# A change to a kernel

A Trainium2 kernel in raw Bass. Each change is traced through the code before it is run; then its result is given, and at the end why.

## The inputs

From the reference program:

~~~python
kernel_name = 'mk_seq_preln_d1_jaxref_r2_58f5d5'
~~~

The reference program's inputs, by name, type and shape:

~~~text
L0_attn_hidden_states: float32 [4, 1024, 1024]
L0_attn_Wq: float32 [1024, 1024]
L0_attn_bq: float32 [1024]
L0_attn_Wk: float32 [1024, 1024]
L0_attn_bk: float32 [1024]
L0_attn_Wv: float32 [1024, 1024]
L0_attn_bv: float32 [1024]
L0_ffn_weight: float32 [1024, 1024]
L0_ffn_scale_weight: float32 [1024]
L0_ffn_bias: float32 [1024]
~~~

## The kernel

This version passes the check below. Parts that the changes do not touch are left out, as marked.

~~~python
from contextlib import ExitStack
import concourse.bass as bass
from concourse import mybir
F32 = mybir.dt.float32
F32R = mybir.dt.float32r
U32 = mybir.dt.uint32
U16 = mybir.dt.uint16
ALU = mybir.AluOpType
ACT = mybir.ActivationFunctionType
AX = mybir.AxisListType
P = 128
BATCH, SEQ, HID, HEADS = 4, 1024, 1024, 16
HD = HID // HEADS
PAIRS = HEADS // 2
KC = HID // P
# ... lines 16 to 22 left out
SLICES = 3 * PAIRS
BUFS = SLICES // 2
# ... lines 25 to 40 left out
def build(nc, rows_in, cols_in, wstream, bq, bk, bv, scale_ffn, bias_ffn, out):
# ... lines 42 to 48 left out
    with ExitStack() as ctx:
        FIRST = TILES // 2
        def sb(name, shape, dt=F32):
            return ctx.enter_context(nc.sbuf_tensor(name, shape, dt))
        def sem(name):
            return ctx.enter_context(nc.semaphore(name))
        xT_hi, xT_lo = sb("xT_hi", [P, KC, SEQ], F32R), sb("xT_lo", [P, KC, SEQ], F32R)
        q_store = sb("q_store", [P, PAIRS, SEQ])
        w_raw = [sb(f"w_raw{b}", [P, KC * P]) for b in range(2)]
        w_hi = [sb(f"w_hi{b}", [P, KC * P], F32R) for b in range(2)]
        w_lo = [sb(f"w_lo{b}", [P, KC * P], F32R) for b in range(2)]
        q_sq = sb("q_sq", [P, SEQ // 2])
        qT_hi, qT_lo = sb("qT_hi", [P, SEQ], F32R), sb("qT_lo", [P, SEQ], F32R)
        kT_hi, kT_lo = sb("kT_hi", [P, SEQ], F32R), sb("kT_lo", [P, SEQ], F32R)
        vT = sb("vT", [P, (TILES + 1) * P])
        v_parts = q_sq[:, 0:3 * P].bitcast(U16).rearrange("p (s x) -> p s x", s=2)
        v_turned = sb("v_turned", [P, 3, 2, 3 * P], U16)
        v_nat = sb("v_nat", [P, TILES + 1, 2, HD + 1])
        probs = sb("probs", [P, SEQ + P])
        p_parts, p_turned = (sb(name, [P, 2 * (SEQ + P)], U16) for name in ("p_parts", "p_turned"))
        pT = [sb(f"pT{b}", [P, SEQ]) for b in range(2)]
        pT_g = sb("pT_g", [P, SEQ + P])
        q_nat, qT_cur = pT[0][:, :].rearrange("p (t d) -> p t d", d=P), pT[1]
        x_buf, x_norm = sb("x_buf", [P, 2, HID]), sb("x_norm", [P, 2, HID])
        ident = sb("ident", [P, P])
        bq_c, bk_c, bv_c = sb("bq_c", [P, PAIRS]), sb("bk_c", [P, PAIRS]), sb("bv_c", [P, PAIRS])
        bias_b = sb("bias_b", [P, HID])
        BLOCK = 32
        stat_cols, stat_turned = bias_b[:, 0:BLOCK], bias_b[:, BLOCK:2 * BLOCK]
        ln_stats, ln_mv = sb("ln_stats", [P, TILES, 2, 6]), sb("ln_mv", [P, TILES, 2])
        ln_var, ln_bits = sb("ln_var", [P, TILES]), sb("ln_bits", [P, TILES], U32)
        ln_rstd, ln_sq, ln_less = (sb(name, [P, TILES]) for name in ("ln_rstd", "ln_sq", "ln_less"))
        ln_minus_half = sb("ln_minus_half", [P, TILES])
        first_sum, first_neg, first_sq = (sb(name, [P, TILES - FIRST]) for name in ("first_sum", "first_neg", "first_sq"))
        zero_c = sb("zero_c", [P, 1])
        norms = sb("norms", [P, TILES, HEADS])
        norm_rows = x_norm[0:HALF_HEADS, :, :]
        mean_b, rstd_b = x_norm[:, 0, :], x_norm[:, 1, :]
        top_val = sb("top_val", [HALF_HEADS, 8])
        top_idx = sb("top_idx", [HALF_HEADS, TOPK], U32)
        idx_f = sb("idx_f", [HALF_HEADS, TOPK])
        idx_eq, idx_dup = sb("idx_eq", [HALF_HEADS, 2, TOPK - 2]), sb("idx_dup", [HALF_HEADS, 2])
        idx_row, idx_dst, idx_skip = (sb(name, [HALF_HEADS, TOPK]) for name in ("idx_row", "idx_dst", "idx_skip"))
        idx_out = sb("idx_out", [HALF_HEADS, 2, TOPK], U32)
        row_base, batch_base = sb("row_base", [HALF_HEADS, 2]), sb("batch_base", [P, 1])
        idx_cols = sb("idx_cols", [P, 2, PAIRS], U32)
        q_sel = sb("q_sel", [P, PAIRS, HD])
        q_pad = sb("q_pad", [P, P])
        gq_hi, gq_lo = sb("gq_hi", [P, P], F32R), sb("gq_lo", [P, P], F32R)
        neg_max = sb("neg_max", [P, 4 * EVENTS])
        row_inv = sb("row_inv", [P, 4 * EVENTS])
        ctx_out = sb("ctx_out", [P, 2, 2, 2, HD])
        g_ctx = q_sel
        lin_c, lin_h = q_store[:, 0:2, :], q_store[:, 2:4, :]
        lin_hb, lin_o = q_store[:, 4:6, :], q_store[:, 6:8, :]
        xlT_hi, xlT_lo = [kT_hi, qT_hi], [kT_lo, qT_lo]
        ahead_x = [x_buf[:, 0, :], x_norm[:, 0, :]]
        ahead_c = bias_b[:, :]
        ahead_hb = [w_raw[b][:, :] for b in range(AHEAD)]
        proj = ctx.enter_context(nc.psum_tensor("proj", [P, 2, 512], F32))
        score = ctx.enter_context(nc.psum_tensor("score", [P, 1024], F32))
        turn = ctx.enter_context(nc.psum_tensor("turn", [P, 1024], F32))
        pv = ctx.enter_context(nc.psum_tensor("pv", [P, 512], F32))
        misc = ctx.enter_context(nc.psum_tensor("misc", [P, 512], F32))
        score_of = [score, turn, score, turn]
        const_in = sem("const_in"); bias_in = sem("bias_in"); ident_zero = sem("ident_zero"); ident_set = sem("ident_set")
        base_set = sem("base_set"); pad_zero = sem("pad_zero"); edge_zero = sem("edge_zero")
        raw_in = [sem(f"raw_in{b}") for b in range(2)]
        raw_first = [sem(f"raw_first{b}") for b in range(2)]
        w_hi_set = sem("w_hi_set")
        w_split = [sem(f"w_split{b}") for b in range(2)]
        first_in = [sem(f"first_in{b}") for b in range(4)]
        rows_loaded = [sem(f"rows_loaded{b}") for b in range(2)]
        last_rows_loaded = [sem(f"last_rows_loaded{b}") for b in range(2)]
        rows_seen = sem("rows_seen"); sums_set = sem("sums_set"); neg_set = sem("neg_set"); squares_set = sem("squares_set"); stat_copied = sem("stat_copied"); stat_set = sem("stat_set"); stat_out = sem("stat_out"); stat_in = sem("stat_in")
        col_in = sem("col_in"); last_col_in = sem("last_col_in"); col_centred = sem("col_centred"); col_scaled = sem("col_scaled")
        ln_step = sem("ln_step"); xn_set = sem("xn_set")
        x_turned = sem("x_turned")
        xT_hi_set = sem("xT_hi_set"); xT_set = sem("xT_set")
        lin_in = [sem(f"lin_in{b}") for b in range(2)]
        lin_first = [sem(f"lin_first{b}") for b in range(2)]
        ln_set = sem("ln_set"); lin_turned = sem("lin_turned"); lin_hi_set = sem("lin_hi_set"); lin_set = sem("lin_set")
        proj_done = [sem(f"proj_done{h}") for h in range(2)]
        proj_free = [sem(f"proj_free{h}") for h in range(2)]
        qT_set = [sem(f"qT_set{h}") for h in range(2)]
        q_turned = [sem(f"q_turned{h}") for h in range(2)]
        q_nat_set = [sem(f"q_nat_set{h}") for h in range(2)]
        q_squared = [sem(f"q_squared{h}") for h in range(2)]
        q_stored = [sem(f"q_stored{h}") for h in range(2)]
        norm_set = sem("norm_set"); norm_turned = sem("norm_turned"); norm_rows_set = sem("norm_rows_set")
        top_step = sem("top_step"); idx_set = sem("idx_set"); idx_dma = sem("idx_dma"); idx_cols_in = sem("idx_cols_in")
        sel_in = [sem(f"sel_in{half}") for half in range(2)]
        qh_set = sem("qh_set"); q_split = sem("q_split")
        k_hi_set = [sem(f"k_hi_set{h}") for h in range(2)]
        scored = sem("scored"); max_set = sem("max_set"); exp_set = sem("exp_set")
        p_parted = sem("p_parted"); p_moved = [sem(f"p_moved{h}") for h in range(2)]; pT_set = sem("pT_set")
        v_parted = sem("v_parted"); v_moved = sem("v_moved"); v_set = sem("v_set")
        m_turned = sem("m_turned"); m_hi_set = sem("m_hi_set"); m_set = sem("m_set")
        pad_set = sem("pad_set")
        pv_done = sem("pv_done")
        pv_free = sem("pv_free")
        inv_set = sem("inv_set")
        ctx_stored = [sem(f"ctx_stored{b}") for b in range(2)]
        scattered = sem("scattered")
        h_set = sem("h_set"); hb_set = sem("hb_set"); lin_done = [sem(f"lin_done{h}") for h in range(2)]
        o_set = sem("o_set")
        ahead_in = [sem(f"ahead_in{b}") for b in range(AHEAD)]
        ahead_h_set = sem("ahead_h_set"); ahead_hb_set = sem("ahead_hb_set"); ahead_norm_set = sem("ahead_norm_set")
        ahead_turned = sem("ahead_turned"); ahead_hi_set = sem("ahead_hi_set"); ahead_split = sem("ahead_split")
        ahead_done = [sem(f"ahead_done{b}") for b in range(AHEAD)]
        ahead_out = [sem(f"ahead_out{b}") for b in range(AHEAD)]
        ahead_stored = sem("ahead_stored")
        o_stored = [sem(f"o_stored{b}") for b in range(2)]
        def window(i):
            lo, hi = max(0, i * BLK - BLK // 2), min(SEQ, (i + 1) * BLK + BLK // 2)
            return lo, hi, lo - (i * BLK - BLK // 2)
        def groups(s):
            if s == 0:
                return [(0, 64, 256), (1, 0, 256)]
            if s == STEPS - 1:
                return [(0, 0, 256), (1, 0, 192)]
            return [(None, 0, 256)]
        def tile_tokens(j):
            return max(0, P * j - 64), min(SEQ, P * j + 64)
        V_PIECES = 3
        V_NEEDS = (1, 2, 3, 3)
        def half_words(s, h):
            return slice(h * HALF, h * HALF + HALF + (P if s == STEPS and h == 1 else 0))
        def pT_of(s):
            return pT_g if s == STEPS else pT[s % 2]
        BANK_USES = (SLICES + 1, SLICES - 1)
        def seat_q(i, half):
            return (1 - i, half) if i < 2 else (half, i)
        def seat(what, j, half):
            if isinstance(j, int) and j == 0:
                return (0 if what == "v" else 1), PAIRS + half
            if isinstance(j, int) and j == PAIRS - 1:
                if what == "v":
                    return 0, 3 * PAIRS - 2 + half
                return ((1, 3 * PAIRS - 2), (0, 3 * PAIRS))[half]
            return half, 2 * j + PAIRS + (0 if what == "v" else 1)
# ... lines 190 to 201 left out
        def apart(eng):
            eng.sem_inc(passed, 1)
        block = ctx.enter_context(nc.Block())
        @block.sync
        def _(sp):
# ... lines 207 to 296 left out
                        spread_scale(n)
                store_ctx(n, hp, 1)
                turn_p(n, hp, STEPS)
                store_ctx(n, hp, 2)
                if hp == HALF_PAIRS - 2 and following:
                    save_stats(n)
                if hp == HALF_PAIRS - 1 and not following:
                    load_ahead()
                if hp == HALF_PAIRS + 1 and not following:
                    load_bias()
                if last:
                    store_ctx(n, hp, STEPS - 1)
            def batch(n, following):
                sp.wait_ge(xT_set, n * X_COUNT + X_COUNT)
                apart(sp)
                for i in range(PAIRS):
                    for h in range(2):
                        sp.wait_ge(q_nat_set[h], n * PAIRS + i + 1)
                        sp.dma_start(q_tiles[:, 4 * h:4 * h + 4, i * P:i * P + P],
                                     q_nat[:, 4 * h:4 * h + 4, :]).then_inc(q_stored[h], 16)
                    if following and i == 0:
                        load_rows(n, 0)
                    if following and i == PAIRS // 2:
                        load_rows(n, 1)
                for k in range(V_PIECES):
                    turn_v(n, 0, k)
                for hp in range(PAIRS):
                    stores(n, hp, following)
            for b in range(2):
                sp.dma_start(w_raw[b][:, :], wstream[b]).then_inc(raw_first[b], 16)
            with sp.Fori(0, BATCH - 1) as n:
                batch(n, True)
            batch(BATCH - 1, False)
            def load_pair(j):
                for b in range(2):
                    sp.wait_ge(h_set, 2 * j + b + 1)
                    apart(sp)
                    load_x(2 * j + 2 + b, b)
            EARLY = (BATCH - 1) * TILES - AHEAD
            for b in range(AHEAD):
                sp.wait_ge(ahead_out[b], 2)
                sp.dma_start(out_tiles[b], ahead_hb[b]).then_inc(ahead_stored, 16)
            with sp.Fori(0, EARLY // 2 - 1) as j:
                load_pair(j)
            sp.wait_ge(scattered, 16 * BATCH * PAIRS)
            with sp.Fori(EARLY // 2 - 1, REST // 2 - 1) as j:
                load_pair(j)
            for b in range(2):
                sp.wait_ge(o_stored[b], 16 + 16 * REST // 2)
            sp.wait_ge(ahead_stored, 16 * AHEAD)
        @block.gpsimd
        def _(pool):
            for b in range(2):
                pool.sem_inc(w_split[b], 1)
                pool.sem_inc(ctx_stored[b], 16)
            pool.memset(ident[:, :], 0.0).then_inc(ident_zero, 1)
            pool.wait_ge(ident_zero, 1)
            pool.affine_select(out=ident[:, :], in_=ident[:, :], compare_op=ALU.not_equal, fill=1.0, base=0,
                               pattern=[[-1, P]], channel_multiplier=1).then_inc(ident_set, 1)
            pool.iota(row_base[:, :], [[HALF_HEADS, 2]], base=0, channel_multiplier=1,
                      allow_small_or_imprecise_dtypes=True).then_inc(base_set, 1)
            pool.memset(q_pad[:, :], 0.0).then_inc(pad_zero, 1)
            def split(n, i, b, count, bank=None, done=None):
                if isinstance(count, int) and count == 0:
                    pool.wait_ge(raw_first[b], 16)
                else:
                    pool.wait_ge(raw_in[b], 16 * count)
                if bank is not None:
                    pool.wait_ge(proj_done[bank], done)
                apart(pool)
                pool.tensor_copy(w_hi[b][:, :], w_raw[b][:, :]).then_inc(w_hi_set, 1)
                pool.wait_ge(w_hi_set, n * SLICES + i + 1)
                pool.tensor_tensor(w_lo[b][:, :], w_raw[b][:, :], w_hi[b][:, :].bitcast(F32),
                                   ALU.subtract).then_inc(w_split[b], 1)
            def load_slice(n, i, count):
                b = i % 2
                pool.wait_ge(w_split[b], count + 2)
                apart(pool)
                pool.dma_start(w_raw[b][:, :], wstream[(i + 2) % SLICES]).then_inc(raw_in[b], 16)
            def load_rows(n, j):
                for b in range(2):
                    pool.wait_ge(rows_seen, n * TILES + 2 * j + b - 1)
                    apart(pool)
                    pool.dma_start(x_buf[:, b, :], rows_in[n * TILES + 2 * j + b + TILES]).then_inc(last_rows_loaded[b], 16)
            def load_column(n, k):
                pool.wait_ge(q_split, n * PAIRS + k + 1)
                apart(pool)
                if k > 0:
                    pool.wait_ge(col_in, n * (16 * (KC - 1)) + 16 * k)
                    apart(pool)
                pool.dma_start(q_store[:, k, :], cols_in[n * KC + k + KC]).then_inc(col_in, 16)
            def load_last_column(n, following):
                if following:
                    pool.wait_ge(rows_seen, n * TILES + TILES)
                    apart(pool)
                pool.dma_start(x_buf[:, 1, :], cols_in[n * KC + 2 * KC - 1]).then_inc(last_col_in, 16)
            def load_x(t, b):
                pool.dma_start(x_buf[:, b, :], rows_in[t + AHEAD]).then_inc(lin_first[b], 16)
                pool.dma_start(lin_c[:, b, :], ctx_tiles[:, t + AHEAD, :]).then_inc(lin_first[b], 16)
            def load_first():
                pool.wait_ge(scattered, 16 * (BATCH - 1) * PAIRS)
                pool.wait_ge(xT_set, ROUNDS * X_COUNT)
                pool.wait_ge(ahead_turned, 1)
                load_x(0, 0)
                load_x(1, 1)
            def split_query(n, i):
# ... lines 403 to 408 stand in the diff
                    bank, number = seat_q(PAIRS - 2 + (what == "k"), 1)
                else:
                    bank, number = seat(what, j - 1, 1)
                split(n, i, int(what == "k"), n * BUFS + PAIRS // 2 + j, bank, n * BANK_USES[bank] + number + 1)
                if load:
                    load_slice(n, i, n * BUFS + PAIRS // 2 + j)
            def split_next(n, i):
                b = i % 2
                if i < 2:
                    bank, number = seat("vk"[b], PAIRS - 1, 1)
                    split(n, SLICES + i, b, n * BUFS + BUFS + i // 2, bank, n * BANK_USES[bank] + number + 1)
                    load_slice(n, i, n * BUFS + BUFS)
                else:
                    bank, number = seat_q(i - 2, 1)
                    split(n, SLICES + i, b, n * BUFS + BUFS + i // 2, bank,
                          n * BANK_USES[bank] + BANK_USES[bank] + number + 1)
                    load_slice(n, i, n * BUFS + BUFS + i // 2)
            def store_rows(n, half):
                pool.wait_ge(idx_set, n * 4 + 2 * half + 2)
                apart(pool)
                rows = idx_dram[n].rearrange("(g h s) -> h g s", g=2, s=TOPK)
                pool.dma_start(rows[half * HALF_HEADS:(half + 1) * HALF_HEADS], idx_out[:, :, :]).then_inc(idx_dma, 16)
            def load_columns(n, half):
                pool.wait_ge(idx_dma, n * 32 + 16 * half + 16)
                apart(pool)
                rows = idx_dram[n].rearrange("(g e r s) -> r s g e", g=2, r=2, s=TOPK)
                pairs = slice(half * HALF_PAIRS, (half + 1) * HALF_PAIRS)
                for g in range(2):
                    for r in range(2):
                        pool.dma_start(idx_cols[r * TOPK:r * TOPK + TOPK, g, pairs], rows[r, :, g, pairs],
                                       allow_slow_non_contiguous=True).then_inc(idx_cols_in, 16)
            def gather(n, half):
                pool.wait_ge(idx_cols_in, n * 128 + 64 * half + 64)
                if half == 0:
                    for h in range(2):
                        pool.wait_ge(q_stored[h], n * (16 * PAIRS) + 16 * PAIRS + 16)
                apart(pool)
                for hp in range(half * HALF_PAIRS, (half + 1) * HALF_PAIRS):
                    pool.indirect_dma_start(q_sel[:, hp, :], None, q_rows,
                                            bass.IndirectOffsetOnAxis(ap=idx_cols[:, 0, hp:hp + 1], axis=0)
                                            ).then_inc(sel_in[half], 16)
            def add_bias(t, b):
                pool.wait_ge(h_set, t + 1)
                pool.tensor_tensor(lin_hb[:, b, :], lin_h[:, b, :], bias_b[:, :], ALU.add).then_inc(hb_set, 1)
            def add_bias_ahead(n, b):
                pool.wait_ge(ahead_h_set, b + 1)
                pool.wait_ge(w_split[b], (n + 1) * BUFS + 1)
                pool.tensor_tensor(ahead_hb[b], ahead_x[b], bias_b[:, :], ALU.add).then_inc(ahead_hb_set, 1)
            def scatter(n):
                for b in range(2):
                    pool.wait_ge(ctx_stored[b], (n + 1) * (16 * PAIRS * STEPS // 2) + 16)
                pool.wait_ge(pv_free, n * (PAIRS * EVENTS) + PAIRS * EVENTS + 1)
                apart(pool)
                for hp in range(PAIRS):
                    pool.indirect_dma_start(ctx_rows, bass.IndirectOffsetOnAxis(ap=idx_cols[:, 1, hp:hp + 1], axis=0),
                                            g_ctx[:, hp, :], None, bounds_check=ROWS - 1, oob_is_err=False
                                            ).then_inc(scattered, 16)
            def batch(n, following):
                for i in range(5, PAIRS):
                    split_query(n, i)
                for what in "vk":
                    split_pair(n, what, 0)
                if following:
                    load_rows(n, 2)
                split_pair(n, "v", 1)
                store_rows(n, 0)
                load_column(n, 0)
                load_columns(n, 0)
                split_pair(n, "k", 1)
# ... lines 478 to 491 stand in the diff
                    load_column(n, hp + 1)
                if following:
                    for i in range(4):
                        split_next(n, i)
                    split_next(n, 4)
                    scatter(n)
                    pool.wait_ge(scattered, (n + 1) * (16 * PAIRS))
                else:
                    pool.wait_ge(bias_in, 16)
                    for b in range(AHEAD):
                        add_bias_ahead(n, b)
                    load_first()
                    for b in range(2):
                        add_bias(b, b)
                    scatter(n)
            for b in range(2):
                split(0, b, b, 0)
                load_slice(0, b, 0)
            for i in range(2, 5):
                split_query(0, i)
            with pool.Fori(0, BATCH - 1) as n:
                batch(n, True)
            batch(BATCH - 1, False)
            with pool.Fori(1, REST // 2) as j:
                for b in range(2):
                    pool.wait_ge(o_set, 4 * j + 2 * b)
                    add_bias(2 * j + b, b)
        @block.tensor
        def _(pe):
            pe.wait_ge(ident_set, 1)
            pe.wait_ge(edge_zero, 2)
            def project(b, half, bank, part, lo_ready=None):
                terms = [(w, x, k) for w, x in ((w_hi, xT_hi), (w_lo, xT_hi), (w_hi, xT_lo)) for k in range(KC)]
                for m in range(12 * part, 12 * part + 12):
                    w, x, k = terms[m]
                    if m == 2 * KC and lo_ready is not None:
                        pe.wait_ge(xT_set, lo_ready)
                    mm = pe.matmul(proj[:, bank, :], w[b][:, k * P:k * P + P], x[:, k, half * HALF:half * HALF + HALF],
                                   start=(m == 0), stop=(m == 23), skip_group_check=True)
                return mm
            def project_part(n, seated, b, count, half, part, lo_ready=None):
                bank, number = seated
                if part == 0:
                    if half == 0:
                        pe.wait_ge(w_split[b], count + 2)
                    pe.wait_ge(proj_free[bank], n * BANK_USES[bank] + number + 1)
                mm = project(b, half, bank, part, lo_ready)
                if part == 1:
                    mm.then_inc(proj_done[bank], 1)
            def project_query(n, i, half):
                for part in range(2):
                    project_part(n, seat_q(i, half), i % 2, n * BUFS + i // 2, half, part)
            def project_pair(n, what, j, half, part):
                project_part(n, seat(what, j, half), int(what == "k"), n * BUFS + PAIRS // 2 + j, half, part)
            def turn_first(t):
                src, bank = q_store[:, t, :], (score_banks, turn_banks)[t % 2]
                pe.wait_ge(xn_set, t + 1)
                for h in range(2):
                    if t >= 2:
                        pe.wait_ge(xT_set, 2 * (t - 2) + h + 1)
                    for k in range(KC // 2):
                        c = h * HALF + k * P
                        mm = pe.transpose(bank[h][:, k * P:k * P + P], src[:, c:c + P], ident[:, :])
                    mm.then_inc(x_turned, 1)
            def turn_q(n, hp, h):
                pe.wait_ge(qT_set[h], n * (PAIRS - 2) + hp - 1)
                for t in range(4):
                    last = pe.transpose(turn[:, h * 512 + t * P:h * 512 + t * P + P],
# ... lines 560 to 689 left out
            def part_of(n, hp, k):
                if isinstance(hp, int) and hp == PAIRS - 2:
                    what, half = "vkvk"[k // 2], k // 4
                else:
                    what, half = "vvkk"[k // 2], (k // 2) % 2
                project_pair(n, what, hp + 1, half, k % 2)
            def last_part(n, following, k):
# ... lines 697 to 700 left out
                if following:
                    project_part(n + 1, seat_q(b, half), b, n * BUFS + BUFS, half, k % 2, ready if k % 2 else None)
# ... lines 703 to 757 left out
            def opening_q(b, quarter, part):
                half, at = divmod(quarter, 2)
                if part == 0 and quarter == 0:
                    pe.wait_ge(w_split[b], 2)
# ... lines 762 to 766 left out
                terms = [(w, x, k) for w, x in ((w_hi, xT_hi), (w_lo, xT_hi), (w_hi, xT_lo)) for k in range(KC)]
# ... lines 768 to 851 left out
        def _(act):
# ... lines 853 to 858 left out
            act.copy(pT_g[:, SEQ:SEQ + 1], ident[:, 0:1])
            turn8 = turn[:, :].rearrange("p (k t) -> p k t", k=KC)
            def first_hi(t):
                bank = (score_banks, turn_banks)[t % 2]
                for h in range(2):
                    act.wait_ge(x_turned, 2 * t + h + 1)
                    act.copy(xT_hi[:, 4 * h:4 * h + 4, t * P:t * P + P],
                             bank[h].rearrange("p (k t) -> p k t", t=P)).then_inc(xT_hi_set, 1)
            def column_hi(n, i, half):
                k, tok = COLS[i], slice(half * HALF, half * HALF + HALF)
                act.wait_ge(col_scaled, n * KC + i + 1)
                if i == 0:
                    bank, number = seat("k", PAIRS - 1, half)
                    act.wait_ge(proj_done[bank], n * BANK_USES[bank] + number + 1)
                apart(act)
                act.copy(xT_hi[:, k, tok], column(k)[:, tok]).then_inc(xT_hi_set, 1)
            def early_q_out(n, hp, h):
                bank, number = seat_q(hp, h)
                act.wait_ge(proj_done[bank], n * BANK_USES[bank] + number + 1)
                apart(act)
                act.activation(q_store[:, hp, h * HALF:h * HALF + HALF], proj[:, bank, :], ACT.Identity,
                               bias=bq_c[:, hp:hp + 1]).then_inc(proj_free[bank], 1)
            def q_out(n, hp, h):
                bank, number = seat_q(hp, h)
                act.wait_ge(proj_done[bank], n * BANK_USES[bank] + number + 1)
                apart(act)
                tok = slice(h * HALF, h * HALF + HALF)
                act.activation(qT_cur[:, tok], proj[:, bank, :], ACT.Identity,
                               bias=bq_c[:, bass.ds(hp, 1)]).then_inc(qT_set[h], 1)
                act.activation(q_store[:, bass.ds(hp, 1), tok].rearrange("p a t -> p (a t)"), proj[:, bank, :], ACT.Identity,
                               bias=bq_c[:, bass.ds(hp, 1)]).then_inc(proj_free[bank], 1)
            def q_nat_out(n, hp, h):
                act.wait_ge(q_turned[h], n * PAIRS + hp + 1)
                act.wait_ge(q_squared[h], n * PAIRS + hp + 1)
                act.wait_ge(q_stored[h], n * (16 * PAIRS) + hp * 16 + 16)
                act.copy(q_nat[:, 4 * h:4 * h + 4, :].rearrange("p t d -> p (t d)"),
                         turn[:, h * 512:h * 512 + 512]).then_inc(q_nat_set[h], 1)
            def norms_out(n, half):
                act.wait_ge(norm_turned, n * 2 + half + 1)
                act.wait_ge(top_step, n * (2 * TOP_LINKS) + half * TOP_LINKS)
                apart(act)
                act.copy(norm_rows[:, 0, :], score[0:HALF_HEADS, :]).then_inc(norm_rows_set, 1)
            def q_pairs_out(n, j, norms_too=False):
                q_out(n, 2 * j, 0)
                q_out(n, 2 * j, 1)
                q_nat_out(n, 2 * j, 0)
                if norms_too:
                    norms_out(n, 0)
                q_out(n, 2 * j + 1, 0)
                q_nat_out(n, 2 * j, 1)
                q_out(n, 2 * j + 1, 1)
                q_nat_out(n, 2 * j + 1, 0)
                q_nat_out(n, 2 * j + 1, 1)
            def v_out(n, hp, h):
                bank, number = seat("v", hp, h)
                act.wait_ge(proj_done[bank], n * BANK_USES[bank] + number + 1)
                act.wait_ge(v_parted, (n * PAIRS + hp) * V_PIECES + 2 + h)
                apart(act)
                act.activation(vT[:, HD + h * HALF:HD + h * HALF + HALF], proj[:, bank, :], ACT.Identity,
                               bias=bv_c[:, bass.ds(hp, 1)]).then_inc(proj_free[bank], 1)
            def k_hi_out(n, hp, h):
                bank, number = seat("k", hp, h)
                act.wait_ge(proj_done[bank], n * BANK_USES[bank] + number + 1)
                apart(act)
                act.activation(kT_hi[:, h * HALF:h * HALF + HALF], proj[:, bank, :], ACT.Identity,
                               bias=bk_c[:, bass.ds(hp, 1)]).then_inc(k_hi_set[h], 1)
            def join_v(n, hp, k):
                u = n * PAIRS + hp
                act.wait_ge(v_moved, u * (16 * V_PIECES) + 16 * k + 32)
                if not (isinstance(hp, int) and hp == 0):
                    act.wait_ge(pv_done, u * EVENTS)
                apart(act)
# ... lines 931 to 936 stand in the diff
            def exps(u, s, h):
                act.wait_ge(max_set, u * (2 * EVENTS) + 2 * s + h + 1)
                act.wait_ge(p_parted, u * (2 * EVENTS) + 2 * s + h + 1)
                for b in range(2):
                    lo, hi, col = window(2 * s + b)
                    at, g = h * 512 + b * 256 + col, 4 * s + 2 * h + b
                    last = act.activation(probs[:, at:at + hi - lo], score_of[s][:, at:at + hi - lo], ACT.Exp,
                                          bias=neg_max[:, g:g + 1])
                last.then_inc(exp_set, 1)
            def global_exps(u):
                act.wait_ge(max_set, u * (2 * EVENTS) + 2 * EVENTS)
                act.wait_ge(p_parted, u * (2 * EVENTS) + 2 * STEPS + 2)
                g = 4 * STEPS
                act.activation(probs[:, HD:HD + SEQ], score[:, :], ACT.Exp, bias=neg_max[:, g:g + 1]).then_inc(exp_set, 2)
            def join_p(n, hp, s):
                i = n * (PAIRS * EVENTS) + hp * EVENTS + s
                for h in range(2):
                    words = half_words(s, h)
                    act.wait_ge(p_moved[h], 16 * i + 32)
                    if h == 0 and s in (2, 3):
                        act.wait_ge(pv_done, i - 1)
                    elif isinstance(hp, int) and hp == 0 and s == 0:
                        act.wait_ge(q_stored[h], n * (16 * PAIRS) + 16 * PAIRS + 16)
                        act.wait_ge(q_squared[h], n * PAIRS + PAIRS + 1)
                    apart(act)
                    act.copy(pT_of(s)[:, words].bitcast(U16).rearrange("p (x s) -> p s x", s=2),
                             p_turned[:, 2 * words.start:2 * words.stop].rearrange("p (s x) -> p s x", s=2)).then_inc(pT_set, 1)
            def lin_hi(t, b):
                act.wait_ge(lin_turned, t + 1)
                act.copy(xlT_hi[b][:, :].rearrange("p (k t) -> p k t", k=KC), turn8).then_inc(lin_hi_set, 1)
            def ahead_hi(b):
                act.wait_ge(ahead_turned, b + 1)
                bank, number = seat("vk"[b], PAIRS - 1, 1)
                act.wait_ge(proj_done[bank], (BATCH - 1) * BANK_USES[bank] + number + 1)
                act.copy(w_hi[b][:, :].rearrange("p (k t) -> p k t", k=KC), turn8).then_inc(ahead_hi_set, 1)
            def attend(n, hp, following=True):
                u = n * PAIRS + hp
                opens, early, last = (isinstance(hp, int) and hp == x for x in (0, PAIRS - 2, PAIRS - 1))
                ahead = last and not following
                def columns(place):
                    if early or last:
                        for i in HI_AT.get((hp, place), ()):
                            column_hi(n, i, int(last))
                def out(what, h, b):
                    if not last:
                        (v_out if what == "v" else k_hi_out)(n, hp + 1, h)
                    elif following:
                        early_q_out(n + 1, b % 2, b // 2)
                if opens:
                    join_v(n, hp, 0)
                for h in range(2):
                    exps(u, 0, h)
                if opens:
                    for k in range(1, V_PIECES):
                        join_v(n, hp, k)
                if ahead:
                    ahead_hi(1)
                if not opens:
                    join_p(n, hp - 1, STEPS)
                columns(0)
                for h in range(2):
                    exps(u, 1, h)
                join_p(n, hp, 0)
                if not opens:
                    join_v(n, hp, 0)
                out("v", 0, 0)
                columns(1)
                for h in range(2):
                    exps(u, 2, h)
                if not (early or last):
                    out("v", 1, 2)
                join_p(n, hp, 1)
# ... lines 1009 to 1014 stand in the diff
                exps(u, 3, 0)
                gq_hi_out(u)
                exps(u, 3, 1)
                if early:
                    out("v", 1, 2)
                join_p(n, hp, 2)
                columns(3)
                if not last:
                    act.wait_ge(scored, u * EVENTS + EVENTS)
                    out("k", 0, 1)
                else:
                    out("v", 1, 2)
                global_exps(u)
                join_p(n, hp, STEPS - 1)
                columns(4)
# ... lines 1030 to 1035 stand in the diff
                            q_nat_out(n + 1, 0, h)
                    else:
                        lin_hi(0, 0)
                    join_p(n, hp, STEPS)
            def batch(n, following):
                for h in range(2):
                    q_nat_out(n, 1, h)
                q_pairs_out(n, 1)
                q_pairs_out(n, 2, norms_too=True)
                q_pairs_out(n, 3)
                v_out(n, 0, 0)
                k_hi_out(n, 0, 0)
                v_out(n, 0, 1)
                norms_out(n, 1)
                k_hi_out(n, 0, 1)
                attend(n, 0)
                with act.Fori(1, PAIRS - 2) as hp:
                    attend(n, hp)
                attend(n, PAIRS - 2, following)
                attend(n, PAIRS - 1, following)
            spare = [pT_g[:, 0:SEQ], qT_cur[:, :]]
            def first_sums(t):
                k = t - FIRST
                act.wait_ge(first_in[t % 4], 32)
                if k > 1:
                    act.wait_ge(sums_set, k - 1)
                act.activation(spare[k % 2], q_store[:, t, :], ACT.Identity,
                               accum_out=first_sum[:, t - FIRST:t - FIRST + 1]).then_inc(sums_set, 1)
            def first_squares(t):
                k = t - FIRST
                if k > 1:
                    act.wait_ge(squares_set, k - 1)
                act.activation(spare[k % 2], q_store[:, t, :], ACT.Square, bias=first_neg[:, t - FIRST:t - FIRST + 1],
                               accum_out=first_sq[:, t - FIRST:t - FIRST + 1]).then_inc(squares_set, 1)
            for t in range(FIRST, TILES):
                first_sums(t)
            act.wait_ge(sums_set, TILES - FIRST)
            act.mul(first_neg[:, :], first_sum[:, :], -1.0 / HID).then_inc(neg_set, 1)
            act.wait_ge(neg_set, 1)
            first_squares(FIRST)
            first_hi(0)
            first_hi(1)
            first_squares(FIRST + 1)
            first_hi(2)
            first_squares(FIRST + 2)
            first_squares(FIRST + 3)
            first_hi(3)
            for t in range(FIRST, TILES):
                first_hi(t)
            act.wait_ge(const_in, 48)
            for h in range(2):
                for hp in range(2):
                    early_q_out(0, hp, h)
            for h in range(2):
                q_nat_out(0, 0, h)
            with act.Fori(0, BATCH - 1) as n:
                batch(n, True)
            batch(BATCH - 1, False)
            def store_out(t, b):
                act.wait_ge(o_set, 2 * t + 4)
                apart(act)
                act.dma_start(out_tiles[t + AHEAD], lin_o[:, b, :]).then_inc(o_stored[b], 16)
            lin_hi(1, 1)
            with act.Fori(0, REST // 2 - 1) as j:
                for b in range(2):
                    store_out(2 * j + b, b)
                    lin_hi(2 * j + b + 2, b)
            for b in range(2):
                store_out(REST - 2 + b, b)
        @block.vector
        def _(dve):
# ... lines 1107 to 1171 left out
            def normalise(src, dst, i, done):
                dve.tensor_scalar(dst, src, ln_mv[:, i, 0:1], ln_rstd[:, i:i + 1], ALU.subtract, ALU.mult).then_inc(done, 1)
# ... lines 1174 to 1197 left out
            def column_scale(n, i, following):
# ... lines 1199 to 1206 left out
                if following:
                    dve.tensor_tensor(column(k), column(k), mean_b, ALU.subtract).then_inc(col_centred, 1)
# ... lines 1209 to 1211 left out
            def first_lo(t):
                bank = (score_banks, turn_banks)[t % 2]
                for h in range(2):
                    dve.wait_ge(xT_hi_set, 2 * t + h + 1)
                    at = (slice(None), slice(4 * h, 4 * h + 4), slice(t * P, t * P + P))
                    dve.tensor_tensor(xT_lo[at], bank[h].rearrange("p (k t) -> p k t", t=P), xT_hi[at].bitcast(F32),
                                      ALU.subtract).then_inc(xT_set, 1)
            def column_lo(n, i, half):
# ... lines 1220 to 1222 left out
                dve.tensor_tensor(xT_lo[:, k, tok], column(k)[:, tok], xT_hi[:, k, tok].bitcast(F32),
                                  ALU.subtract).then_inc(xT_set, 1)
# ... lines 1225 to 1233 left out
            def split_q(u, hp):
# ... lines 1235 to 1237 left out
                dve.scalar_tensor_tensor(qT_lo[:, :], src, HD ** -0.5, qT_hi[:, :].bitcast(F32),
                                         ALU.mult, ALU.subtract).then_inc(q_split, 1)
            def k_lo_out(n, hp, h):
# ... lines 1241 to 1243 left out
                dve.scalar_tensor_tensor(kT_lo[:, tok], proj[:, bank, :], bk_c[:, bass.ds(hp, 1)],
                                         kT_hi[:, tok].bitcast(F32), ALU.add, ALU.subtract).then_inc(proj_free[bank], 1)
# ... lines 1246 to 1297 left out
            def gq_lo_out(u):
                dve.wait_ge(m_hi_set, u + 1)
                dve.tensor_tensor(gq_lo[:, :], misc[:, 0:P], gq_hi[:, :].bitcast(F32), ALU.subtract).then_inc(m_set, 1)
# ... lines 1301 to 1346 left out
            def ahead_norm(what, k):
                steps = FIRST_STEPS + ROW_STEPS
                if what == "add":
                    dve.wait_ge(ahead_in[k], 32)
                    dve.tensor_tensor(ahead_x[k], ahead_x[k], ahead_c, ALU.add).then_inc(ahead_h_set, 1)
                elif what == "moments":
                    dve.wait_ge(ahead_h_set, k + 1)
                    moments(ahead_x[k], k, last=(k == AHEAD - 1))
                elif what == "roots":
# ... lines 1356 to 1359 left out
            def ahead_lo(b):
                dve.wait_ge(ahead_hi_set, b + 1)
                lo, hi = (x[b][:, :].rearrange("p (k t) -> p k t", k=KC) for x in (w_lo, w_hi))
                dve.tensor_tensor(lo, turn8, hi.bitcast(F32), ALU.subtract).then_inc(ahead_split, 1)
# ... lines 1364 to 1388 left out
            def lin_lo(t, b):
                dve.wait_ge(lin_hi_set, t + 1)
                lo, hi = (x[b][:, :].rearrange("p (k t) -> p k t", k=KC) for x in (xlT_lo, xlT_hi))
                dve.tensor_tensor(lo, turn8, hi.bitcast(F32), ALU.subtract).then_inc(lin_set, 1)
# ... lines 1393 to 1600 left out
~~~

## The check

Each version is built for the chip and then run in the instruction-level simulator with its race detector on. The run must end, and the outputs must be finite and agree with the reference within bounds. A version can fail by a data race, a semaphore race, a deadlock, NaN or inf, wrong values, a read of memory that it has not written, or a refusal by the build. The simulator fills memory that was never written with NaN and refuses most reads of bytes that still belong to an earlier tile. The race detector takes semaphore waits and drains, with what follows from them, as order. Queue order serves between TensorE's matmuls and transposes, except in the row-tile case below; on another engine it does not order a compute instruction's write after an earlier compute instruction's read, whatever the distance. It also counts as data races, when nothing orders them, two engines on one PSUM bank and 32-partition quadrant, reads included; two matmuls from different row tiles of one tiling mode into one bank and quadrant; and two Pool instructions in which different Q7 cores both read or both write the same 16 partitions, the cores being counted from each operand's start partition. A wait on an engine's compute instruction covers its earlier compute instructions. Most reads of SBUF or PSUM bytes last written under another tensor's name are refused, padding included.

## Change 1, to the kernel above

~~~diff
--- before.py
+++ after.py
@@ -403,6 +403,14 @@
                 bank, number = seat_q(i - 2, 1)
                 split(n, i, i % 2, n * BUFS + i // 2, bank, n * BANK_USES[bank] + number + 1)
                 load_slice(n, i, n * BUFS + i // 2)
+            def split_low(n, what, j, load=True):
+                i, b = PAIRS + 2 * j + (what == "k"), int(what == "k")
+                pool.wait_ge(w_hi_set, n * SLICES + i + 1)
+                apart(pool)
+                pool.tensor_tensor(w_lo[b][:, :], w_raw[b][:, :], w_hi[b][:, :].bitcast(F32),
+                                   ALU.subtract).then_inc(w_split[b], 1)
+                if load:
+                    load_slice(n, i, n * BUFS + PAIRS // 2 + j)
             def split_pair(n, what, j, load=True):
                 i = PAIRS + 2 * j + (what == "k")
                 if isinstance(j, int) and j == 0:
@@ -478,14 +486,14 @@
                 gather(n, 0)
                 for hp in range(PAIRS - 2):
                     j = hp + 2
-                    split_pair(n, "v", j, load=following or j < PAIRS - 1)
+                    split_low(n, "v", j, load=following or j < PAIRS - 1)
                     if hp == HALF_PAIRS - 1:
                         store_rows(n, 1)
                     if hp == 0 and following:
                         load_rows(n, 3)
                     if hp == 1:
                         load_last_column(n, following)
-                    split_pair(n, "k", j, load=following or j < PAIRS - 1)
+                    split_low(n, "k", j, load=following or j < PAIRS - 1)
                     if hp == HALF_PAIRS - 1:
                         load_columns(n, 1)
                         gather(n, 1)
@@ -931,6 +939,11 @@
                 act.copy(v_nat[:, 3 * k:3 * k + 3, :, 0:HD].rearrange("p t h d -> p (t h) d").bitcast(U16)
                          .rearrange("p x (d s) -> p s x d", s=2),
                          v_turned[:, k, :, :].rearrange("p s (x d) -> p s x d", d=HD)).then_inc(v_set, 1)
+            def weight_hi(n, what, j):
+                b = int(what == "k")
+                act.wait_ge(raw_in[b], 16 * (n * BUFS + PAIRS // 2 + j))
+                apart(act)
+                act.copy(w_hi[b][:, :], w_raw[b][:, :]).then_inc(w_hi_set, 1)
             def gq_hi_out(u):
                 act.wait_ge(m_turned, u + 1)
                 act.copy(gq_hi[:, :], misc[:, 0:P]).then_inc(m_hi_set, 1)
@@ -1009,6 +1022,8 @@
                 if not opens:
                     for k in range(1, V_PIECES):
                         join_v(n, hp, k)
+                if not (early or last):
+                    weight_hi(n, "v", hp + 2)
                 if last:
                     out("k", 0, 1)
                 columns(2)
@@ -1030,6 +1045,8 @@
                 if early and not following:
                     ahead_hi(0)
                 out("k", 1, 3)
+                if not (early or last):
+                    weight_hi(n, "k", hp + 2)
                 if last:
                     if following:
                         for h in range(2):
~~~

### Trace

1. The hunks in order.
- Hunk 1 adds `split_low` on Pool: a wait on `w_hi_set`, the subtract into `w_lo[b]` counted on `w_split[b]`, then `load_slice`.
- Hunk 2 replaces `split_pair` by `split_low` in the Pool loop for j = 2..7. Gone with it are Pool's wait on `raw_in`, its wait on `proj_done`, and its own copy into `w_hi`.
- Hunk 3 adds `weight_hi` on ACT: a wait on `raw_in[b]`, then a copy `w_raw[b]` to `w_hi[b]` counted on `w_hi_set`.
- Hunk 4 calls `weight_hi(n, "v", hp + 2)` after the later `join_v` calls.
- Hunk 5 calls `weight_hi(n, "k", hp + 2)` after `out("k", 1, 3)`. Both calls are skipped for early and last.

2. Trip counts. PAIRS = 8, SLICES = 24, BUFS = 12. Pool runs hp = 0..5, so j = 2..7. ACT runs `attend(n, 0)`, the loop 1..5, then 6 and 7, with 6 and 7 skipped: hp + 2 = 2..7. Both sides make 12 per batch. In batch n the total stays 24: Pool copies slices 0..11 and ACT slices 12..23. In the first batch slices 0..4 are split before the loop, and in later batches the previous `split_next` supplies them. The total agrees.

3. Does ACT overwrite `w_hi[b]` while PE still reads it? For v, `out("v", 1, 2)` precedes `weight_hi`. It runs `v_out(n, hp + 1, 1)`, which waits `proj_done` for pair hp + 1, half 1. That is the last PE read of `w_hi[0]`, so the overwrite is ordered. For k, `out("k", 1, 3)` waits `proj_done` for half 1 of k, the last reader of `w_hi[1]`. For hp = 0 these are pair 1, for hp = 5 pair 6. This closes, and through `w_hi_set` the later Pool write of `w_lo[b]` inherits the order.

4. Raw data. ACT waits `raw_in[b]` at 16 * (12n + 4 + j). For n = 0, j = 2 that is 96; j = 7 gives 176. This equals the value that `split` was given as `count`. The reload of `w_raw[b]` comes only after `w_split[b]` reaches count + 2, and the subtract behind that waited for ACT's copy. So both readers finish before the DMA writes, provided Pool's wait on `w_hi_set` really denotes ACT's copy.

5. Legality. ACT reads SBUF F32 and writes SBUF F32R with a plain copy, as its other `*_hi` copies do into F32R tensors. No new tensor appears. `w_hi[b]` is read by Pool through `bitcast(F32)` under the same tensor. No space changes.

6. `w_hi_set` now has two producers. Pool's `split` issues its copy with `.then_inc(w_hi_set, 1)` and waits `w_hi_set >= n * SLICES + i + 1`. Take n = 0, k of pair 1: i = 8 + 2 + 1 = 11, so it waits for 12. ACT's first increment is v of pair 2, i = 12, meant as the 13th. Can ACT's increment arrive before Pool's 12th?

7. What ACT needs for v of pair 2: `raw_in[0] >= 96`. That DMA is issued by `load_slice` inside `split_pair(n, "v", 1)`. The Pool order after it is `store_rows(n, 0)`, `load_column(n, 0)`, `load_columns(n, 0)`, then `split_pair(n, "k", 1)`. So the raw data can land well before Pool copies k of pair 1; Pool stands meanwhile on `idx_set`, `q_split` and `idx_dma`, and then on `proj_done` of k pair 0.

8. What else precedes it on ACT in `attend(n, 0)`: `exps(u, 0..2)`, `join_v`, `join_p(n, 0, 0)`, `join_p(n, 0, 1)` and `out("v", 0, 0)`, `out("v", 1, 2)`. The last needs v of pair 1 projected, which uses `w_split[0]`. In `part_of` for hp = 0 the parts are "vvkk", so v, half 1 is projected before the first k part. The observed `proj_done` therefore does not include k of pair 1. `gq_hi_out(u)`, which depends on the gather issued after k of pair 1, comes after `weight_hi`. The first ACT wait on k of pair 1 is `out("k", 0, 1)`, later still.

9. Could another wait supply the order? `max_set` for s = 2 depends on PE's scores. If PE issued the first k part ahead of that score, ACT would inherit `w_split[1]` of pair 1. PE's attend body is left out, so this is not settled by printed lines. ACT's own sequence places `out("v", 1, 2)` after `exps(u, 2)` and `out("k", 0, 1)` after the wait on all `scored`, which fits k parts following the third score. Nothing printed makes ACT wait for Pool's 12th copy.

10. The consequence: after slice 10 the count is 11. ACT's increment can make it 12, and Pool's wait for 12 then passes while its own copy of k of pair 1 is in flight. The subtract would read `w_hi[1]` before it is written. The Trainium skill's GPSIMD page says consecutive Pool instructions are no barrier between the cores. Each core works on its own partitions here, but the wait is still met by a different increment than the one intended, and the two increments are unordered.

11. Other boundaries. From j = 2 to 7 all increments come from ACT in program order, and Pool's waits 13..24 follow it. Before `split_next(n, 0)` Pool has waited for 24, so its 25th follows all ACT increments. The next batch meets the same boundary again, 36 against 37.

12. Deadlock? ACT's v of pair j waits for a load Pool issues after `split_low` v of j - 1, whose copy ACT made one attend earlier; k likewise. `gather(n, 0)` stands before the first `split_low`, and `gather(n, 1)` follows k of pair 5, copied at the end of `attend(n, 3)`, ahead of `gq_hi_out` for u = 4. No cycle shows.

13. Weighing: buffers, counts and slots close; the mixed producers of `w_hi_set` at the step from slice 11 to slice 12 do not. A semaphore race is the forecast, with a data race on `w_hi[1]` as its possible companion. The unseen PE order is the remaining doubt.

Verdict before the run: it fails with a semaphore race (chance of passing: 21 in 100).

### Result

The version failed with a semaphore race.

~~~text
SemaphoreRace: Activation (I-7513) increments semaphore 111:w_hi_set from 12 to 13 and is not ordered after Pool (I-2407)'s wait for it >= 12, which can be met by Pool (I-2403) (incremented it to 12) and also by this update: on hardware the wait may pass after either.
~~~

## Trying a fix

Steps 6 to 10 found this fault. Pool (I-2403) is the copy of slice 11 in `split`, I-2407 its wait for 12, and Activation (I-7513) the copy in `weight_hi`, moving `w_hi_set` 111 from 12 to 13. The repair gives each producer its own count.

~~~diff
--- before.py
+++ after.py
@@ -116,5 +116,5 @@
         raw_in = [sem(f"raw_in{b}") for b in range(2)]
         raw_first = [sem(f"raw_first{b}") for b in range(2)]
-        w_hi_set = sem("w_hi_set")
+        w_hi_set = sem("w_hi_set"); w_hi_acted = sem("w_hi_acted")
         w_split = [sem(f"w_split{b}") for b in range(2)]
         first_in = [sem(f"first_in{b}") for b in range(4)]
@@ -366,5 +366,5 @@
                 apart(pool)
                 pool.tensor_copy(w_hi[b][:, :], w_raw[b][:, :]).then_inc(w_hi_set, 1)
-                pool.wait_ge(w_hi_set, n * SLICES + i + 1)
+                pool.wait_ge(w_hi_set, n * BUFS + i + 1)
                 pool.tensor_tensor(w_lo[b][:, :], w_raw[b][:, :], w_hi[b][:, :].bitcast(F32),
                                    ALU.subtract).then_inc(w_split[b], 1)
@@ -406,5 +406,5 @@
             def split_low(n, what, j, load=True):
                 i, b = PAIRS + 2 * j + (what == "k"), int(what == "k")
-                pool.wait_ge(w_hi_set, n * SLICES + i + 1)
+                pool.wait_ge(w_hi_acted, n * BUFS + i - BUFS + 1)
                 apart(pool)
                 pool.tensor_tensor(w_lo[b][:, :], w_raw[b][:, :], w_hi[b][:, :].bitcast(F32),
@@ -425,9 +425,9 @@
                 if i < 2:
                     bank, number = seat("vk"[b], PAIRS - 1, 1)
-                    split(n, SLICES + i, b, n * BUFS + BUFS + i // 2, bank, n * BANK_USES[bank] + number + 1)
+                    split(n, BUFS + i, b, n * BUFS + BUFS + i // 2, bank, n * BANK_USES[bank] + number + 1)
                     load_slice(n, i, n * BUFS + BUFS)
                 else:
                     bank, number = seat_q(i - 2, 1)
-                    split(n, SLICES + i, b, n * BUFS + BUFS + i // 2, bank,
+                    split(n, BUFS + i, b, n * BUFS + BUFS + i // 2, bank,
                           n * BANK_USES[bank] + BANK_USES[bank] + number + 1)
                     load_slice(n, i, n * BUFS + BUFS + i // 2)
@@ -944,5 +944,5 @@
                 act.wait_ge(raw_in[b], 16 * (n * BUFS + PAIRS // 2 + j))
                 apart(act)
-                act.copy(w_hi[b][:, :], w_raw[b][:, :]).then_inc(w_hi_set, 1)
+                act.copy(w_hi[b][:, :], w_raw[b][:, :]).then_inc(w_hi_acted, 1)
             def gq_hi_out(u):
                 act.wait_ge(m_turned, u + 1)
~~~

Pool alone now raises `w_hi_set`: 12 copies per batch, slices 0 to 11, and `split_next` waits for 12n + 13 to 12n + 17. ACT alone raises `w_hi_acted`, 12 per batch in program order, and `split_low` waits for 12n + 1 to 12n + 12. Buffer reuse stays ordered through `proj_done`, `raw_in` and `w_split`. The remaining risks are a left-out wait on `w_hi_set`, one more semaphore, and a hidden fault in a left-out body; none looks likely. Chance of passing: 88 in 100.

The patched version passed the check.

The run bears out the cause: with two counts, Pool's waits on `w_hi_set` can be met by its own copies only, and no second fault appeared, though the patched version was not run on a chip. The patch cures the fault at the cost of one more semaphore and keeps what the change set out to do: ACT still makes the 12 copies per batch. The renumbering in `split_next` was not tested alone. The forecast's risk of a left-out wait on `w_hi_set` did not show.

## Why change 1 failed

The deciding rule comes from the message: a wait for a count is refused when an increment not ordered after it can meet it in place of the intended one. Before the change Pool was the only producer of `w_hi_set`, and each copy was followed by the wait for it before the next copy, so no later increment could stand in.

On a chip the wait could pass early. Whether stale bytes follow is unclear: copy and subtract use the same partitions on each core, and the skill page warns only about bytes written by a different core.

The trace in hindsight. Steps 6 to 8 decided it; their count of 12 agrees with the message, and their `raw_in` of 96 and Pool order agree with the printed code.

Step 10, "The subtract would read `w_hi[1]` before it is written", is false as stated: an early wait only permits that, each core rereads its own partitions, and no stale read was reported.

Step 12, "ACT's v of pair j waits for a load Pool issues after `split_low` v of j - 1", fails at j = 2, where `split_pair(n, "v", 1)` issues it. Step 4, "This equals the value that `split` was given as `count`", is wrong as worded: in batch 0 `count` is 6 to 11, and it is `split`'s wait at `16 * count` that equals 96 to 176.

Step 9 rested on left-out PE lines; the message settles that no order came from there. The companion data race of step 13 was not reported, and the patched version passed with its buffer order as the change left it.

To carry over. When part of a producer's work moves to another engine but keeps incrementing the same semaphore, check at each hand-over count whether the new engine's first increment is ordered after the old engine's last wait, or after the increments that this wait counts. Either order makes it safe; it races when it is ordered after neither and can meet the wait in place of the intended one.
